# A change to a kernel

A Trainium2 kernel in raw Bass. Each change is traced through the code before it is run; then its result is given, and at the end why.

## The inputs

From the reference program:

~~~python
kernel_name = 'mk_decoder_postln_d1_seqx_r4_6a3bc6'
~~~

The reference program's inputs, by name, type and shape:

~~~text
x: float32 [64, 128, 256]
ctx_1024: float32 [64, 128, 256]
L0_attn_Wq: float32 [256, 256]
L0_attn_Wk: float32 [256, 256]
L0_attn_Wv: float32 [256, 256]
L0_attn_Wf: float32 [256, 256]
L0_attn_bf: float32 [256]
L0_attn_Wg: float32 [256, 256]
L0_attn_Wout: float32 [256, 256]
L0_attn_gamma: float32 [256]
L0_attn_beta: float32 [256]
L0_xattn_Wq: float32 [256, 256]
L0_xattn_bq: float32 [256]
L0_xattn_Wk: float32 [256, 256]
L0_xattn_bk: float32 [256]
L0_xattn_Wv: float32 [256, 256]
L0_xattn_bv: float32 [256]
L0_xattn_Wo: float32 [256, 256]
L0_xattn_bo: float32 [256]
L0_ffn_w_gate: float32 [768, 256]
L0_ffn_w_up: float32 [768, 256]
L0_ffn_w_down: float32 [256, 768]
~~~

## The kernel

This version passes the check below. Parts that the changes do not touch are left out, as marked.

~~~python
from contextlib import ExitStack
import concourse.bass as bass
from concourse import mybir
ALU = mybir.AluOpType
ACT = mybir.ActivationFunctionType
AX = mybir.AxisListType
F32 = mybir.dt.float32
F16 = mybir.dt.float16
BF16 = mybir.dt.bfloat16
I16 = mybir.dt.int16
U16 = mybir.dt.uint16
RMAX = bass.bass_isa.ReduceOp.max
P = 128
B, S, D = 64, 128, 256
# ... lines 15 to 18 left out
FF = 768
FC = FF // P
# ... lines 21 to 25 left out
QMAX = 32767.0
TINY = 1e-12
SIG_TOP = 65535.0 / 65536.0
class Chain:
    def __init__(self, eng, sem, start=0):
        self.eng, self.sem, self.start, self.n = eng, sem, start, 0
    def did(self, ins):
        ins.then_inc(self.sem, 1)
        self.n += 1
    def wait(self):
        self.eng.wait_ge(self.sem, self.start + self.n)
# ... lines 37 to 42 left out
def recurrence_block(nc, t, w, x_d, o_d):
# ... lines 44 to 46 left out
    NR = 4
# ... lines 48 to 56 left out
    with ExitStack() as ctx:
        def sb(name, shape, dt=F32):
            return ctx.enter_context(nc.sbuf_tensor(name, shape, dt))
        def sem(name):
            return ctx.enter_context(nc.semaphore(name))
        def bank(name):
            return ctx.enter_context(nc.psum_tensor(name, [P, 512], F32))
# ... lines 64 to 107 left out
        X = [bank(f"rec_x{i}") for i in range(4)]
        W = F + E
        WX, WU, WD = 4, 2 * FC * KC // 4, KC * FC // 4
        loaded = [sem(f"rec_loaded{i}") for i in range(2)]
        stored = [sem(f"rec_stored{i}") for i in range(2)]
# ... lines 113 to 132 left out
        with nc.Block() as block:
            @block.sync
            def _(sp):
# ... lines 136 to 140 left out
                def store(pair, slot):
                    sp.wait_ge(q["out_ready"], pair + 1)
                    sp.dma_start(o_d[bass.ds(2 * pair, 1)].rearrange("b t d -> (b t) d"), o[:, slot, 0:D]).then_inc(stored[slot], 16)
                    for chunk in range(NC):
                        sp.dma_start(o_d[bass.ds(2 * pair + 1, 1), rows(chunk)].rearrange("b t d -> (b t) d"),
                                     o[rows(place(1, chunk)), slot, D:]).then_inc(stored[slot], 16)
# ... lines 147 to 182 left out
            def _(pool):
                G = nc.gpsimd
# ... lines 185 to 240 left out
            def _(pe):
                T = nc.tensor
# ... lines 243 to 309 left out
                def across_half(n, part):
# ... lines 311 to 315 left out
                    for hd in range(part * HH, (part + 1) * HH):
                        for b in range(2):
                            at = slice(b * D + hd * HD, b * D + (hd + 1) * HD)
                            src, dst = halves[b], halves[1 - b]
# ... lines 320 to 322 left out
                def across_quarter(n, part):
# ... lines 324 to 326 left out
                    for hd in range(part * HH, (part + 1) * HH):
                        for b in range(2):
                            at = slice(b * D + hd * HD, b * D + (hd + 1) * HD)
                            for chunk in (0, 2):
                                src, dst = rows(place(b, chunk)), rows(place(b, chunk + 1))
# ... lines 332 to 334 left out
                def weights():
# ... lines 336 to 342 left out
                    up = [raw_ff[:, a, c_, kc * P:(kc + 1) * P] for kc in range(KC) for a in range(2) for c_ in range(FC)]
# ... lines 344 to 418 left out
            def _(act):
                A = nc.scalar
                A.preload_act_table_set("natural_log_exp_and_others")
                def turned(p):
                    act.wait_ge(q["x_made"], p + 1)
                    A.activation(xT.rearrange("p k n -> p (k n)"), F[0][:], ACT.Copy).then_inc(q["xT_ready"], 1)
                def step(p, s, before, front, back):
# ... lines 426 to 438 left out
                    for m in range(2):
                        A.activation(qm[:, s, :, m], F[1].rearrange("p (k n) -> p k n", k=KC), ACT.Copy,
                                     scale=parity[:, m:m + 1]).then_inc(q["q_ready"], 1)
# ... lines 442 to 444 left out
                    for k in range(NE):
                        act.wait_ge(q["e_made"], NE * p + k + 1)
                        for asks, r in USES[k]:
                            out = um[:, s, r] if asks else e[:, s, r]
                            A.activation(out, E[(s + k) % 2][:], ACT.Exp, bias=hidden[:, asks, r:r + 1] if r < NR else 0.0,
                                         scale=-1.0 if asks else 1.0).then_inc(q["e_ready"], 1)
                        if k == 1 and not (isinstance(p, int) and p == NP - 1):
                            turned(p + 1)
                def weights():
# ... lines 454 to 456 left out
                    for i in range(WU + WD):
                        high = t["w_uh"][:, i * 512:(i + 1) * 512] if i < WU else t["w_dh"][:, (i - WU) * 512:(i - WU + 1) * 512]
# ... lines 459 to 465 left out
            def _(dve):
# ... lines 467 to 532 left out
                            dve.sem_inc(qw["part"], 1)
                    chunks = su.rearrange("p (c n) -> p c n", c=2 * FC)
                    h.did(V.tensor_reduce(t["top_u"][:], chunks, AX.X, ALU.max))
# ... lines 536 to 547 left out
                def weights():
                    for i in range(WU + WD):
                        g = i if i < WU else i - WU
                        high, low = [t[n][:, g * 512:(g + 1) * 512] for n in (("w_uh", "w_ul") if i < WU else ("w_dh", "w_dl"))]
                        dve.wait_ge(qw["high"], i + 1)
                        V.tensor_tensor(low, W[(WX + i) % len(W)][:], high, ALU.subtract).then_inc(qw["split"], 1)
# ... lines 554 to 565 left out
                def split(p):
                    dve.wait_ge(q["h_ready"], p + 1)
                    wait_if(dve, q["e_made"], NE * p)
                    V.tensor_tensor(nlo[:], nl[:], nh[:], ALU.subtract).then_inc(q["n_ready"], 1)
                def weighted(n, s, part):
# ... lines 571 to 575 left out
                    src = e[:, s, 0:NR] if part == 0 else e[:, s, NR:]
# ... lines 577 to 640 left out
def attention_block(nc, t, x_d, ctx_d, o_d):
    NP = B // 2
    NR = 4
    with ExitStack() as ctx:
        def sb(name, shape, dt=F32):
            return ctx.enter_context(nc.sbuf_tensor(name, shape, dt))
        def sem(name):
            return ctx.enter_context(nc.semaphore(name))
        def bank(name):
            return ctx.enter_context(nc.psum_tensor(name, [P, 512], F32))
# ... lines 651 to 683 left out
        X = [bank(f"att_s{i}") for i in range(NR)]
# ... lines 685 to 710 left out
        with nc.Block() as block:
# ... lines 712 to 724 left out
            def _(pe):
                T = nc.tensor
# ... lines 727 to 867 left out
            def _(act):
                A = nc.scalar
# ... lines 870 to 878 left out
                def inverse(n):
# ... lines 880 to 885 left out
                    A.activation(rc[:], ld[:], ACT.Exp, scale=-1.0).then_inc(q["rc_ready"], 1)
                def context(p):
                    act.wait_ge(q["cT_made"], p + 1)
                    A.activation(flat(cT), F[1][:], ACT.Copy).then_inc(q["cT_ready"], 1)
                def step(p, s, before, front, attn, tail):
                    n0 = 2 * p - 2
                    if front:
                        act.wait_ge(q["xT_made"], p + 1)
                        A.activation(flat(xT), F[0][:], ACT.Copy).then_inc(q["xT_ready"], 1)
# ... lines 895 to 898 left out
                        for kc in range(KC):
                            A.activation(ogb[:, kc], F[2][:, kc * 2 * P:(kc + 1) * 2 * P], ACT.Identity,
                                         bias=t["beta"][:, kc:kc + 1], scale=t["gamma"][:, kc:kc + 1]).then_inc(q["ogb_ready"], 1)
                    if tail:
                        inverse(n0 - 1)
                    if attn:
                        act.wait_ge(q["x1T_made"], p)
                        A.activation(flat(x1T), F[0][:], ACT.Copy).then_inc(q["x1T_ready"], 1)
# ... lines 907 to 911 left out
                    if attn:
                        for kc in range(KC):
                            act.wait_ge(q["q_made"], 2 * p - 1 + kc)
                            for m in range(2):
                                A.activation(qm[:, kc, m], F[kc][:, 0:2 * P], ACT.Identity,
                                             bias=t["bq_half"][:, m, kc:kc + 1], scale=t["half"][:, m:m + 1]).then_inc(q["q_ready"], 1)
                    if front:
# ... lines 919 to 921 left out
                        A.activation(th[:], F[2][:], ACT.Tanh, scale=0.5).then_inc(q["th_ready"], 1)
# ... lines 923 to 931 left out
                act.wait_ge(qw["ready"], 1)
                steps(act, step)
            @block.vector
            def _(dve):
                V = nc.vector
                def constants():
# ... lines 938 to 943 left out
                    c.did(V.tensor_reduce(t["half"][:], own.rearrange("p (j m) -> p m j", m=2), AX.X, ALU.add))
# ... lines 945 to 949 left out
                    c.did(V.tensor_scalar(t["half"][:], t["half"][:], 1.0 / HD ** 0.5, None, ALU.mult))
# ... lines 951 to 957 left out
                    dve.sem_inc(qw["ready"], 1)
                def maxima(n):
# ... lines 960 to 962 left out
                    for j in range(NR):
# ... lines 964 to 966 left out
                        V.tensor_reduce(mneg[:, 4 * j:4 * j + 4], X[j].rearrange("p (h k) -> p h k", h=4),
                                        AX.X, ALU.max, negate=True).then_inc(q["s_taken"], 1)
# ... lines 969 to 973 left out
                def att(n):
                    dve.wait_ge(q["rc_ready"], n + 1)
                    V.tensor_tensor(attT.rearrange("p k n -> p (k n)"), NUM, rc[:], ALU.mult).then_inc(q["att_ready"], 1)
                def residual(n, s, b, pair):
# ... lines 978 to 980 left out
                    V.tensor_tensor(res2[:, b], BA[:, 0:D], x1b[:, s, b], ALU.add).then_inc(q["res2_ready"], 1)
                def stats2(n, b):
# ... lines 983 to 988 left out
                    V.tensor_scalar(mv_2[:, b, 1:2], mv_2[:, b, 1:2], EPS, None, ALU.add).then_inc(q["var_2"], 1)
                def apply2(n, b):
                    dve.wait_ge(q["rstd_2"], n + 1)
                    x2 = t["x2"][:, bass.ds(n, 1), :].rearrange("p a d -> p (a d)")
                    V.tensor_scalar(x2, res2[:, b], mv_2[:, b, 0:1], rs_2[:, b:b + 1], ALU.subtract, ALU.mult).then_inc(q["x2_ready"], 1)
                    dve.wait_ge(q["x2_ready"], n + 1)
                    V.tensor_reduce(t["x2_top"][:, bass.ds(n, 1)], x2, AX.X, ALU.max, apply_absolute_value=True)
                def stats(src, st, mv, var, chain, p):
# ... lines 997 to 1003 left out
                    V.tensor_scalar(mv[:, :, 1], mv[:, :, 1], EPS, None, ALU.add).then_inc(var, 1)
                def apply(src, mv, rs, rstd, out, ready, p):
                    dve.wait_ge(rstd, p + 1)
                    for b in range(2):
                        V.tensor_scalar(out[:, b], src[:, b], mv[:, b, 0:1], rs[:, b:b + 1],
                                        ALU.subtract, ALU.mult).then_inc(ready, 1)
                def stats_o(p, s, before):
                    dve.wait_ge(a_loaded[s], 48 * (before + 1))
# ... lines 1012 to 1019 left out
                def step(p, s, before, front, attn, tail):
# ... lines 1021 to 1031 left out
                    if front:
                        dve.wait_ge(q["th_ready"], p + 1)
                        V.scalar_tensor_tensor(sg[:], th[:], 1.0, F[2][:], ALU.add, ALU.mult).then_inc(q["sg_ready"], 1)
# ... lines 1035 to 1037 left out
                        V.tensor_tensor(yT.rearrange("p k n -> p (k n)"), sg[:], ogb.rearrange("p k n -> p (k n)"),
                                        ALU.mult).then_inc(q["y_ready"], 1)
# ... lines 1040 to 1047 left out
                    if front:
                        dve.wait_ge(q["wout_made"], p + 1)
                        wait_if(dve, q["x1_ready"], 2 * p)
                        V.tensor_tensor(res1.rearrange("p b d -> p (b d)"), xs[:, s].rearrange("p b d -> p (b d)"),
                                        F[2][:], ALU.add).then_inc(q["res1_ready"], 1)
# ... lines 1053 to 1068 left out
            def _(pool):
                G = nc.gpsimd
                def power(var, v, mv, rs, rstd):
                    pool.wait_ge(var, v)
                    G.tensor_tensor(rs, mv, t["half_pow"][:, 0:rs.shape[1]], ALU.pow).then_inc(rstd, 1)
                def step(p, s, before, front, attn, tail):
# ... lines 1075 to 1079 left out
                    if front:
                        power(q["var_1"], p + 1, mv_1[:, :, 1], rs_1[:], q["rstd_1"])
                        pool.wait_ge(q["x1_ready"], 2 * p + 2)
                        if tail:
                            pool.wait_ge(q["res2_ready"], n0)
                        G.tensor_tensor(x1b[:, s], x1[:], t["bo"][:].unsqueeze(1).to_broadcast([P, 2, D]),
                                        ALU.add).then_inc(q["x1b_ready"], 1)
                    if attn:
# ... lines 1088 to 1094 stand in the diff
    HC = FC // 2
    NG = 2 * NT
    W = HC * TOK
    I_MULT = 65536.0
    with ExitStack() as ctx:
        def sb(name, shape, dt=F32):
            return ctx.enter_context(nc.sbuf_tensor(name, shape, dt))
        def sem(name):
            return ctx.enter_context(nc.semaphore(name))
        top = sb("ff_top", [P, 2 * FC, NT])
        topg = sb("ff_topg", [P, NG])
        topr = sb("ff_topr", [P, 2 * FC])
        top1 = sb("ff_top1", [P, 2])
        topa = sb("ff_topa", [P, 2])
        sc = sb("ff_scales", [P, 16])
        cf = sb("ff_coef", [P, 2 * FC])
        peak = sb("ff_peak", [1, 1])
        ones_row = sb("ff_ones_row", [1, P])
        S_X, R_X, S_U, S_G, R_U, R_G, S_2, R_2, K_2, S_UO, R_O, K_O, K_Y, K_US = range(14)
        def one(i):
            return sc[:, i:i + 1]
# ... lines 1116 to 1119 left out
        whole = sb("ff_whole", [P, 2, 2, W], I16)
        with ExitStack() as c2:
            fixed_u = c2.enter_context(nc.sbuf_tensor("s2_other", [P, 2, W], U16))
        fixed_i = sb("s3_other", [P, 2, W], I16)
        src = sb("ff_in", [P, 2, W])
        ob = sb("ff_out", [P, 2, 2, W])
        with ExitStack() as c3:
            xq = c3.enter_context(nc.sbuf_tensor("ff_xq", [P, NT, 2, KC, TOK], F16))
        src2 = sb("ff_in2", [P, 2, W])
        srcs = (src, src2)
        whole4 = sb("s4_whole", [P, 2, 2, W], I16)
        hi = sb("s4_high", [P, 2, 2, W], F16)
        lo = sb("s4_low", [P, 2, 2, W], F16)
        y = sb("s4_y", [P, 2, BT * D])
        on = sb("s4_out", [P, 2, BT, D])
        st = sb("s4_st", [P, 2, BT, 6])
        mv = sb("s4_mv", [P, 2, BT, 2])
        rs = sb("s4_rs", [P, 2, BT])
# ... lines 1138 to 1149 stand in the diff
            return t[name][:, ((kc * 2 + a) * FC + c) * P:((kc * 2 + a) * FC + c + 1) * P]
        def chunk_products(T, bank_, a, c, tile, done):
            terms = [(wp, xp, kc) for kc in range(KC) for wp, xp in (("w_uh", 0), ("w_uh", 1), ("w_ul", 0))]
            for i, (wp, xp, kc) in enumerate(terms):
                m = T.matmul(bank_[:], weights(wp, kc, a, c), tile[:, xp, kc],
                             start=(i == 0), stop=(i == len(terms) - 1))
            m.then_inc(done, 1)
        def xq_tile(n):
            return xq[:, bass.ds(n, 1)].rearrange("p a h k n -> p (a h) k n")
        with nc.Block() as block:
            @block.sync
            def _(sp):
                for u in range(2):
# ... lines 1163 to 1168 stand in the diff
                def load(n, u, s):
                    sp.dma_start(srcs[u][:, s], part(g_d, n, s)).then_inc(loaded[u][s], 16)
# ... lines 1171 to 1180 stand in the diff
                        sp.wait_ge(stored[u][s], 16 * (NT // 2))
# ... lines 1182 to 1188 stand in the diff
                    for u in range(2):
                        for s in range(2):
                            sp.wait_ge(q["fixed"], 2 + 2 * (NT + 2 + 2 * j + u) + s + 1)
                            load(2 * j + u + 4, u, s)
                            store(u_d, NT + 2 + 2 * j + u, 2 * j + u + 2, u, s)
                for u in range(2):
                    for s in range(2):
                        sp.wait_ge(stored[u][s], 16 * (NT - 1))
                def fetch(p, n, u):
                    for s in range(2):
                        sp.wait_ge(q4["whole"], 2 * (p - 2) + s + 1)
                        sp.dma_start(ob[:, u, s], part(u_d, n, s)).then_inc(loaded4[u][s], 16)
                def give(p, n, u):
                    sp.wait_ge(q4["outs"], BT + BT * (p + 1))
                    sp.dma_start(out_d[bass.ds(n * BT, BT)].rearrange("b t d -> t b d"), on[:, u]).then_inc(stored4[u], 16)
# ... lines 1204 to 1208 left out
                with sp.Fori(0, NT // 2 - 3) as j:
# ... lines 1210 to 1212 left out
                for p in range(NT - 4, NT):
                    give(p, p - 2, p % 2)
                for u in range(2):
                    sp.wait_ge(stored4[u], 16 + 8 * NT)
            @block.scalar
# ... lines 1218 to 1223 stand in the diff
                def high(n, s):
                    act.wait_ge(q1["whole"], n + 1)
                    act.wait_ge(q1["turned"], 2 * n + 1)
                    A.activation(xh[:, s], xi[:, s], ACT.Copy).then_inc(q1["high"], 1)
                def keep(n):
                    for h in range(2):
# ... lines 1230 to 1280 stand in the diff
                    for s in range(2):
                        act.wait_ge(q4["whole"], 2 * p + s + 1)
                        act.wait_ge(q4["made"], 2 * p + 2)
                        A.activation(hi[:, u, s], whole4[:, u, s], ACT.Copy).then_inc(q4["high"], 1)
                def normed(p, u, before):
                    act.wait_ge(stored4[u], 16 * (before + 1))
                    act.wait_ge(q4["shift"], p + 1)
                    for b in range(BT):
                        A.activation(on[:, u, b], y[:, u, b * D:(b + 1) * D], ACT.Identity, bias=nb[:, u, b:b + 1],
                                     scale=rs[:, u, b:b + 1]).then_inc(q4["outs"], 1)
                high4(0, 0)
                high4(1, 1)
                with act.Fori(0, NT // 2 - 1) as j:
# ... lines 1294 to 1299 left out
            def _(pe):
                T = nc.tensor
                pe.sem_inc(q1["turned"], 4)
                pe.sem_inc(q4["made"], 4)
                def turn(n, s):
                    pe.wait_ge(q1["low"], n + 1)
                    for h, x in ((0, xh), (1, xl)):
                        pe.wait_ge(q1["kept"], 2 * n + h + 1)
                        for kc in range(KC):
                            for b in range(BT):
                                m = T.transpose(turnb[h][:, (kc * BT + b) * P:(kc * BT + b + 1) * P],
                                                x[:, s, b * D + kc * P:b * D + (kc + 1) * P], t["ident_h"][:])
                        m.then_inc(q1["turned"], 1)
# ... lines 1313 to 1321 stand in the diff
                T.matmul(banks[1][:, 0:1], ones_row[:], peak[:], start=True, stop=True).then_inc(q1["row"], 1)
                turn(0, 0)
                with pe.Fori(0, NT // 2 - 1) as j:
                    for u in range(2):
                        turn(2 * j + u + 1, (u + 1) % 2)
                        products(2 * j + u)
# ... lines 1328 to 1348 stand in the diff
                    for s in range(2):
                        for xp, ready, wps in ((hi, "high", ("w_dh", "w_dl")), (lo, "low", ("w_dh",))):
                            pe.wait_ge(q4[ready], 2 * p + s + 1)
                            pe.sem_inc(q["seen"], 1)
                            for b in range(BT):
                                out = banks[2 * u + b // 2][:, b % 2 * D:(b % 2 + 1) * D]
                                for k in range(HC):
                                    at = slice(k * TOK + b * S, k * TOK + (b + 1) * S)
                                    col = slice((s * HC + k) * D, (s * HC + k + 1) * D)
                                    for i, wp in enumerate(wps):
                                        m = T.matmul(out, xp[:, u, s, at], t[wp][:, col],
                                                     start=(s == 0 and xp is hi and b % 2 == 0 and k == 0 and i == 0),
                                                     stop=(s == 1 and xp is lo and k == HC - 1), skip_group_check=True)
                                if s == 1 and xp is lo and b % 2 == 1:
                                    m.then_inc(q4["made"], 1)
                with pe.Fori(0, NT // 2) as j:
                    for u in range(2):
                        down(2 * j + u, u)
            @block.gpsimd
# ... lines 1368 to 1385 stand in the diff
                    G.tensor_tensor(rs[:, u], mv[:, u, :, 1], t["half_pow"][:, 0:BT], ALU.pow).then_inc(q4["rstd"], 1)
                with pool.Fori(0, NT // 2) as j:
                    for u in range(2):
                        power(2 * j + u, u)
            @block.vector
            def _(dve):
                V = nc.vector
                v = Chain(dve, q["chain"])
                dve.sem_inc(q["maxed"], 4)
                dve.sem_inc(q4["summed"], 4)
                def all_parts(k):
                    v.wait()
                    dve.sem_inc(q["part"], 1)
                    dve.wait_ge(q["all"], k)
                v.did(V.memset(ones_row[:], 1.0))
                v.did(V.tensor_reduce(top1[:, 0:1], t["x2_top"][:], AX.X, ALU.max))
                v.wait()
                dve.sem_inc(q1["peak"], 1)
                dve.wait_ge(q1["row"], 1)
                v.did(V.tensor_reduce(peak[:], banks[0][0:1, 0:P], AX.X, ALU.max))
                v.wait()
                dve.sem_inc(q1["peak"], 1)
                dve.wait_ge(q1["row"], 2)
                v.did(V.tensor_scalar(one(S_X), banks[1][:, 0:1], 1.0 / QMAX, TINY, ALU.mult, ALU.max))
                v.wait()
                v.did(V.reciprocal(one(R_X), one(S_X)))
                v.wait()
                dve.sem_inc(q1["maxed"], 6)
                def integers(n, s):
                    V.tensor_scalar(xi[:, s], t["x2"][:, bass.ds(n * BT, BT), :].rearrange("p b d -> p (b d)"),
                                    one(R_X), None, ALU.mult).then_inc(q1["whole"], 1)
                def rest(n, s):
# ... lines 1418 to 1431 stand in the diff
                rest(0, 0)
                rest(1, 1)
                with dve.Fori(0, (NT - 2) // 2) as j:
                    for u in range(2):
# ... lines 1436 to 1459 stand in the diff
                    V.tensor_tensor(ob[:, u, s], whole[:, u, s], other[:, s], ALU.mult).then_inc(q["prod"], 1)
                def largest(m, k, u, s):
# ... lines 1462 to 1471 stand in the diff
                    for s in range(2):
                        dve.wait_ge(q["rounded"], m * FC + (s + 1) * HC)
                        dve.wait_ge(stored[u][s], 16 * (stores + 1))
# ... lines 1475 to 1486 stand in the diff
                v.wait()
                v.did(V.reciprocal(one(R_2), one(S_2)))
                v.wait()
                v.did(V.tensor_scalar(one(K_2), one(R_2), one(S_G), 1.0 / I_MULT, ALU.mult, ALU.mult))
                v.wait()
                dve.sem_inc(q["ready"], 1)
                v.did(V.tensor_scalar(one(K_US), one(S_U), one(S_2), None, ALU.mult))
                for u in range(2):
                    sweep3(NT + u, u, u, NT // 2 - 1)
                with dve.Fori(0, NT // 2 - 1) as j:
                    for u in range(2):
# ... lines 1498 to 1504 stand in the diff
                v.wait()
                v.did(V.reciprocal(one(R_O), one(S_UO)))
                v.wait()
                v.did(V.tensor_scalar(one(K_O), one(K_US), one(R_O), None, ALU.mult))
                v.did(V.tensor_scalar(one(K_Y), one(S_UO), t["top_d"][:], None, ALU.mult))
                v.wait()
                PER = 2 * BT
                def integers4(u, s):
                    V.tensor_scalar(whole4[:, u, s], ob[:, u, s], one(K_O), None, ALU.mult).then_inc(q4["whole"], 1)
                def rest4(p, u):
                    for s in range(2):
                        dve.wait_ge(q4["high"], 2 * p + s + 1)
                        V.tensor_tensor(lo[:, u, s], whole4[:, u, s], hi[:, u, s], ALU.subtract).then_inc(q4["low"], 1)
                def summed(p, n, u):
                    wait_if(dve, q4["outs"], BT * p)
                    for i in range(2):
                        dve.wait_ge(q4["made"], 4 + 2 * p + i + 1)
                        V.scalar_tensor_tensor(y[:, u, i * 2 * D:(i + 1) * 2 * D], banks[2 * u + i][:], one(K_Y),
                                               t["x2"][:, bass.ds(n * BT + 2 * i, 2), :].rearrange("p b d -> p (b d)"),
                                               ALU.mult, ALU.add).then_inc(q4["summed"], 1)
                def stats(p, u):
# ... lines 1526 to 1534 left out
                    V.tensor_scalar(mv[:, u, :, 1], mv[:, u, :, 1], EPS, None, ALU.add).then_inc(q4["var"], 1)
                def shift(p, u):
                    dve.wait_ge(q4["rstd"], p + 1)
                    V.scalar_tensor_tensor(nb[:, u], mv[:, u, :, 0], -1.0, rs[:, u], ALU.mult,
                                           ALU.mult).then_inc(q4["shift"], 1)
                def step4(p, n, u, before, ahead=True):
                    summed(p, n, u)
                    if ahead:
                        for s in range(2):
                            dve.wait_ge(loaded4[u][s], 16 * (before + 1))
# ... lines 1545 to 1556 left out
                with dve.Fori(0, NT // 2 - 2) as j:
                    for u in range(2):
                        step4(2 * j + u + 2, 2 * j + u, u, j + 1)
                step4(NT - 2, NT - 4, 0, 0, ahead=False)
                step4(NT - 1, NT - 3, 1, 0, ahead=False)
def decoder_layer(nc, x_d, ctx_d, w, out_d):
    with ExitStack() as ctx:
        def sb(name, shape, dt=F32):
            return ctx.enter_context(nc.sbuf_tensor(name, shape, dt))
# ... lines 1566 to 1571 stand in the diff
            "ident": sb("ident", [P, P]), "ident_b": sb("ident_b", [P, P], BF16), "ident_h": sb("ident_h", [P, P], F16),
            "half_pow": sb("half_pow", [P, 4]), "stats_seen": stats_seen,
            "w_uh": sb("w_uh", [P, KC * 2 * FC * P], F16), "w_ul": sb("w_ul", [P, KC * 2 * FC * P], F16),
            "w_dh": sb("w_dh", [P, FC * D], F16), "w_dl": sb("w_dl", [P, FC * D], F16),
            "top_u": sb("top_u", [P, 2 * FC]), "top_d": sb("top_d", [P, 1]),
            "x2": sb("x2", [P, B, D]), "x2_top": sb("x2_top", [P, B]),
        }
        with ExitStack() as early:
            def se(name, shape, dt=F32):
                return early.enter_context(nc.sbuf_tensor(name, shape, dt))
            t.update({
                "half": se("half", [P, 2]), "bq_half": se("bq_half", [P, 2, KC]), "ones_half": se("ones_half", [P, 2, 2 * HD]),
# ... lines 1584 to 1587 left out
                "w_x": se("w_x", [P, 4, KC, D]),
                "gamma": se("gamma", [P, KC]), "beta": se("beta", [P, KC]),
                "bq": se("bq", [P, KC]), "bk": se("bk", [P, KC]),
                "bv": se("bv", [P, D]), "bo": se("bo", [P, D]),
                "v_half": se("v_half", [P, 2, 2, HH, 6 * HD]),
                "raw_ff": se("raw_ff", [P, 2, FC, D]), "raw_down": se("raw_down", [P, KC, FF]),
# ... lines 1594 to 1600 stand in the diff
    "xq": "L0_xattn_Wq", "bq": "L0_xattn_bq", "xk": "L0_xattn_Wk", "bk": "L0_xattn_bk",
    "xv": "L0_xattn_Wv", "bv": "L0_xattn_bv", "xo": "L0_xattn_Wo", "bo": "L0_xattn_bo",
    "gate": "L0_ffn_w_gate", "up": "L0_ffn_w_up", "down": "L0_ffn_w_down",
}
def kernel(**inputs):
    import numpy as np
# ... lines 1607 to 1610 left out
    for short, name in {"x": "x", "ctx": "ctx_1024", **NAMES}.items():
        a = np.ascontiguousarray(inputs[name])
        arrays[f"in_{short}"] = a
        aps[short] = nc.dram_tensor(f"in_{short}", a.shape, mybir.dt.from_np(a.dtype), kind="ExternalInput").ap()
    out = nc.dram_tensor("out_0", (B, S, D), F32, kind="ExternalOutput").ap()
# ... lines 1616 to 1618 left out
~~~

## The check

Each version is built for the chip and then run in the instruction-level simulator with its race detector on. The run must end, and the outputs must be finite and agree with the reference within bounds. A version can fail by a data race, a semaphore race, a deadlock, NaN or inf, wrong values, a read of memory that it has not written, or a refusal by the build. The simulator fills memory that was never written with NaN and refuses most reads of bytes that still belong to an earlier tile.

## Change 1, to the kernel above

~~~diff
--- before.py
+++ after.py
@@ -1088,7 +1088,7 @@
                         power(q["var_2"], n0 + 1, mv_2[:, 0, 1:2], rs_2[:, 0:1], q["rstd_2"])
                 power(q["var_o"], 1, mv_o[:, :, 1], rs_o[:], q["rstd_o"])
                 steps(pool, step)
-def feedforward_block(nc, t, g_d, u_d, out_d):
+def feedforward_block(nc, t, r_d, g_d, u_d, out_d):
     TOK = 512
     NT = B * S // TOK
     BT = TOK // S
@@ -1138,12 +1138,14 @@
         nb = sb("s4_nb", [P, 2, BT])
         banks = [ctx.enter_context(nc.psum_tensor(f"ff_bank{i}", [P, 512], F32)) for i in range(6)]
         turnb = [ctx.enter_context(nc.psum_tensor(f"ff_turn{i}", [P, 1024], F16)) for i in range(2)]
-        q1 = {n: sem("s1_" + n) for n in "peak row whole high low turned kept made maxed".split()}
+        q1 = {n: sem("s1_" + n) for n in "peak row whole high low turned kept made maxed held".split()}
         q = {n: sem("ff_" + n) for n in "chain part all ready made rounded sourced fixed prod maxed seen".split()}
         q4 = {n: sem("s4_" + n) for n in "whole high low made summed var rstd shift outs chain".split()}
         stored, loaded, loaded4 = ([[sem(f"ff_{n}{u}{s}") for s in range(2)] for u in range(2)]
                                    for n in ("stored", "loaded", "fetched"))
         stored4 = [sem(f"s4_stored{u}") for u in range(2)]
+        raw_out = [[sem(f"raw_out{u}{s}") for s in range(2)] for u in range(2)]
+        raw_in = [sem(f"raw_in{s}") for s in range(2)]
         def part(d, n, s):
             return d[bass.ds(n, 1), :, s * W:(s + 1) * W].rearrange("a p n -> (a p) n")
         def weights(name, kc, a, c):
@@ -1163,6 +1165,16 @@
                     sp.sem_inc(stored4[u], 16)
                     for s in range(2):
                         sp.sem_inc(stored[u][s], 16)
+                        sp.sem_inc(raw_out[u][s], 16)
+                def keep_raw(n, u, s):
+                    sp.wait_ge(q1["held"], FC + n * FC + (s + 1) * HC)
+                    sp.dma_start(part(r_d, n, s), ob[:, u, s]).then_inc(raw_out[u][s], 16)
+                def fetch_raw(n, s):
+                    sp.dma_start(src[:, s], part(r_d, n, s)).then_inc(raw_in[s], 16)
+                def refill(m, n):
+                    for s in range(2):
+                        sp.wait_ge(q["rounded"], m * FC + (s + 1) * HC)
+                        fetch_raw(n, s)
                 def store(d, m, n, u, s):
                     sp.wait_ge(q["prod"], 4 + 2 * m + s + 1)
                     sp.dma_start(part(d, n, s), ob[:, u, s]).then_inc(stored[u][s], 16)
@@ -1171,10 +1183,29 @@
                 with sp.Fori(0, NT // 2 - 1) as j:
                     for u in range(2):
                         for s in range(2):
+                            keep_raw(2 * j + u, u, s)
+                for s in range(2):
+                    sp.wait_ge(raw_out[0][s], 16 * 3)
+                    fetch_raw(2, s)
+                for u in range(2):
+                    for s in range(2):
+                        keep_raw(NT - 2 + u, u, s)
+                for u in range(2):
+                    for s in range(2):
+                        sp.wait_ge(raw_out[u][s], 16 * (1 + NT // 2))
+                with sp.Fori(0, NT // 2 - 2) as j:
+                    for u in range(2):
+                        refill(2 * j + u, 2 * j + u + 3)
+                        for s in range(2):
                             store(g_d, 2 * j + u, 2 * j + u + 2, u, s)
+                for u in range(2):
+                    refill(NT - 4 + u, (NT - 1 + u) % NT)
+                    for s in range(2):
+                        store(g_d, NT - 4 + u, NT - 2 + u, u, s)
+                refill(NT - 2, 1)
                 for s in range(2):
                     sp.wait_ge(stored[0][s], 16 * 2)
-                    sp.wait_ge(q["fixed"], 2 + 2 * (NT - 1) + s + 1)
+                    sp.wait_ge(q["rounded"], (NT - 1) * FC + (s + 1) * HC)
                     load(2, 0, s)
                 for u in range(2):
                     for s in range(2):
@@ -1182,7 +1213,7 @@
                 for u in range(2):
                     for s in range(2):
                         store(u_d, NT + u, u, u, s)
-                sp.wait_ge(q["made"], (NT + 3) * FC)
+                sp.wait_ge(q["made"], 3 * FC)
                 for s in range(2):
                     load(3, 1, s)
                 with sp.Fori(0, NT // 2 - 2) as j:
@@ -1218,6 +1249,7 @@
             def _(act):
                 A = nc.scalar
                 act.sem_inc(q1["kept"], 2)
+                act.sem_inc(q1["held"], FC)
                 act.sem_inc(q["prod"], 4)
                 act.sem_inc(q["fixed"], 2)
                 act.sem_inc(q4["outs"], BT)
@@ -1230,51 +1262,69 @@
                         act.wait_ge(q1["turned"], 4 + 2 * n + h + 1)
                         A.activation(xq[:, bass.ds(n, 1), h].rearrange("p a k n -> p (a k n)"),
                                      turnb[h][:], ACT.Copy).then_inc(q1["kept"], 1)
+                def hold(n, u, s, before):
+                    act.wait_ge(raw_out[u][s], 16 * (before + 1))
+                    for k in range(HC):
+                        c = s * HC + k
+                        act.wait_ge(q1["made"], n * FC + c + 1)
+                        A.activation(ob[:, u, s, k * TOK:(k + 1) * TOK], banks[c][:], ACT.Copy).then_inc(q1["held"], 1)
                 high(0, 0)
                 high(1, 1)
+                keep(0)
                 with act.Fori(0, (NT - 2) // 2) as j:
                     for u in range(2):
-                        keep(2 * j + u)
+                        keep(2 * j + u + 1)
+                        hold(2 * j + u, u, 0, j)
                         high(2 * j + u + 2, u)
-                keep(NT - 2)
+                        hold(2 * j + u, u, 1, j)
                 keep(NT - 1)
+                for u in range(2):
+                    for s in range(2):
+                        hold(NT - 2 + u, u, s, NT // 2 - 1)
                 A.preload_act_table_set("sigmoid_and_others")
-                def rounds(m, u, s, a):
+                def rounds(m, u, s, a, from_):
                     act.wait_ge(q["prod"], 2 * m + s + 1)
                     for k in range(HC):
                         c = s * HC + k
-                        act.wait_ge(q["made"], m * FC + c + 1)
-                        A.activation(whole[:, u, s, k * TOK:(k + 1) * TOK], banks[c][:], ACT.Copy,
+                        if a == 0:
+                            act.wait_ge(q["made"], (m - NT) * FC + c + 1)
+                        A.activation(whole[:, u, s, k * TOK:(k + 1) * TOK], from_(c, k), ACT.Copy,
                                      scale=cf[:, a * FC + c:a * FC + c + 1]).then_inc(q["rounded"], 1)
-                def sigmoid(m, u, s):
+                def sigmoid(m, u, s, before):
                     act.wait_ge(q["rounded"], m * FC + (s + 1) * HC)
-                    act.wait_ge(q["fixed"], 2 * m + s + 1)
-                    A.activation(src[:, s], whole[:, u, s], ACT.Sigmoid, scale=one(S_G)).then_inc(q["sourced"], 1)
-                def gate(m, u):
-                    for s in range(2):
-                        rounds(m, u, s, 1)
-                        sigmoid(m, u, s)
+                    act.wait_ge(raw_out[u][s], 16 * (1 + NT // 2))
+                    act.wait_ge(stored[u][s], 16 * (before + 1))
+                    act.wait_ge(q["maxed"], 2 * m + s + 1)
+                    A.activation(ob[:, u, s], whole[:, u, s], ACT.Sigmoid, scale=one(S_G)).then_inc(q["sourced"], 1)
+                def gate(m, u, before):
+                    for s in range(2):
+                        act.wait_ge(raw_in[s], 16 * (m + 1))
+                        rounds(m, u, s, 1, lambda c, k: src[:, s, k * TOK:(k + 1) * TOK])
+                        sigmoid(m, u, s, before)
+                def up(m, u, s):
+                    rounds(m, u, s, 0, lambda c, k: banks[c][:])
                 act.wait_ge(q["ready"], 1)
                 with act.Fori(0, NT // 2) as j:
                     for u in range(2):
-                        gate(2 * j + u, u)
+                        gate(2 * j + u, u, j)
+                act.wait_ge(q["ready"], 2)
                 def level(m, s, x):
                     act.wait_ge(q["prod"], 2 + 2 * m + s + 1)
                     act.sem_inc(q["seen"], 1)
                     A.activation(fixed_i[:, s], x, ACT.Copy, scale=one(K_2)).then_inc(q["fixed"], 1)
                 for u in range(2):
                     for s in range(2):
-                        rounds(NT + u, u, s, 0)
+                        up(NT + u, u, s)
                         if u == 1:
                             level(NT + u, s, ob[:, u, s])
                     if u == 0:
-                        act.wait_ge(q["ready"], 2)
+                        act.wait_ge(q["ready"], 3)
                         for s in range(2):
                             level(NT + u, s, ob[:, u, s])
                 with act.Fori(0, NT // 2 - 1) as j:
                     for u in range(2):
                         for s in range(2):
-                            rounds(NT + 2 + 2 * j + u, u, s, 0)
+                            up(NT + 2 + 2 * j + u, u, s)
                             act.wait_ge(loaded[u][s], 16 * (j + 1))
                             level(NT + 2 + 2 * j + u, s, srcs[u][:, s])
                 def high4(p, u):
@@ -1313,9 +1363,10 @@
                 def products(n):
                     pe.wait_ge(q1["kept"], 2 + 2 * n + 2)
                     tile = xq_tile(n)
-                    for k in range(2 * FC):
-                        pe.wait_ge(q1["maxed"], n * 2 * FC + k + 1)
-                        chunk_products(T, banks[k % 6], k // FC, k % FC, tile, q1["made"])
+                    for c in range(FC):
+                        pe.wait_ge(q1["maxed"], n * FC + c + 1)
+                        pe.wait_ge(q1["held"], n * FC + c + 1)
+                        chunk_products(T, banks[c], 1, c, tile, q1["made"])
                 pe.wait_ge(q1["peak"], 1)
                 T.transpose(banks[0][0:1, 0:P], top1[:, 0:1], t["ident"][:]).then_inc(q1["row"], 1)
                 pe.wait_ge(q1["peak"], 2)
@@ -1328,21 +1379,26 @@
                 turn(NT - 1, 1)
                 products(NT - 2)
                 products(NT - 1)
-                def sweep(m, n, a):
+                def up_first(m, n, held):
                     tile = xq_tile(n)
                     for c in range(FC):
-                        pe.wait_ge(q["rounded"], (m - 1) * FC + c + 1)
-                        chunk_products(T, banks[c], a, c, tile, q["made"])
-                first = xq_tile(2)
-                for c in range(FC):
-                    pe.wait_ge(q1["maxed"], NT * 2 * FC + c + 1)
-                    chunk_products(T, banks[c], 1, c, first, q["made"])
+                        pe.wait_ge(q1["maxed"], (NT + m) * FC + c + 1)
+                        if held:
+                            pe.wait_ge(q1["held"], NT * FC + c + 1)
+                        chunk_products(T, banks[c], 0, c, tile, q1["made"])
+                def up_again(n, taken, done):
+                    tile = xq_tile(n)
+                    for c in range(FC):
+                        pe.wait_ge(taken, done * FC + c + 1)
+                        chunk_products(T, banks[c], 0, c, tile, q["made"])
+                up_first(0, 2, True)
                 with pe.Fori(0, NT - 3) as j:
-                    sweep(j + 1, j + 3, 1)
+                    up_first(j + 1, j + 3, False)
                 for n in range(2):
-                    sweep(NT - 2 + n, n, 1)
-                with pe.Fori(0, NT) as j:
-                    sweep(NT + j, j, 0)
+                    up_first(NT - 2 + n, n, False)
+                up_again(0, q1["maxed"], 2 * NT)
+                with pe.Fori(0, NT - 1) as j:
+                    up_again(j + 1, q["rounded"], NT + j)
                 def down(p, u):
                     for i in range(BT // 2):
                         pe.wait_ge(q4["summed"], 2 * p + i + 1)
@@ -1368,18 +1424,20 @@
             def _(pool):
                 G = nc.gpsimd
                 pool.wait_ge(q["part"], 1)
-                nc.gpsimd.partition_all_reduce(topa[:], top1[:], P, RMAX).then_inc(q["all"], 1)
-                def share(m, s):
+                nc.gpsimd.partition_all_reduce(topa[:, 0:1], top1[:, 0:1], P, RMAX).then_inc(q["all"], 1)
+                def share(m, u, s):
                     pool.wait_ge(q["sourced"], 2 * m + s + 1)
                     pool.wait_ge(q["prod"], 2 + 2 * m + s + 1)
                     pool.sem_inc(q["seen"], 1)
-                    G.tensor_scalar(fixed_u[:, s], src[:, s], I_MULT, 0.0, ALU.mult, ALU.add).then_inc(q["fixed"], 1)
-                with pool.Fori(0, NT) as j:
-                    for s in range(2):
-                        share(j, s)
-                pool.wait_ge(q["part"], 2)
-                nc.gpsimd.partition_all_reduce(topa[:, 0:1], top1[:, 0:1], P, RMAX).then_inc(q["all"], 1)
-                pool.wait_ge(q["part"], 3)
+                    G.tensor_scalar(fixed_u[:, s], ob[:, u, s], I_MULT, 0.0, ALU.mult, ALU.add).then_inc(q["fixed"], 1)
+                with pool.Fori(0, NT // 2) as j:
+                    for u in range(2):
+                        for s in range(2):
+                            share(2 * j + u, u, s)
+                for k in (2, 3):
+                    pool.wait_ge(q["part"], k)
+                    nc.gpsimd.partition_all_reduce(topa[:, 0:1], top1[:, 0:1], P, RMAX).then_inc(q["all"], 1)
+                pool.wait_ge(q["part"], 4)
                 nc.gpsimd.partition_all_reduce(topa[:, 0:1], top1[:, 0:1], P, RMAX).then_inc(q["all"], 1)
                 def power(p, u):
                     pool.wait_ge(q4["var"], p + 1)
@@ -1418,14 +1476,16 @@
                     dve.wait_ge(q1["high"], n + 1)
                     dve.wait_ge(q1["turned"], 2 * n + 2)
                     V.tensor_tensor(xl[:, s], xi[:, s], xh[:, s], ALU.subtract).then_inc(q1["low"], 1)
+                def highest(m, a, n, c):
+                    dve.wait_ge(q1["made"], m * FC + c + 1)
+                    V.tensor_reduce(top[:, a * FC + c, bass.ds(n, 1)], banks[c][:], AX.X, ALU.max,
+                                    apply_absolute_value=True).then_inc(q1["maxed"], 1)
                 def maxima(n, u, ahead):
-                    for k in range(2 * FC):
-                        dve.wait_ge(q1["made"], n * 2 * FC + k + 1)
-                        V.tensor_reduce(top[:, k, bass.ds(n, 1)], banks[k % 6][:], AX.X, ALU.max,
-                                        apply_absolute_value=True).then_inc(q1["maxed"], 1)
-                        if ahead and k == 1:
+                    for c in range(FC):
+                        highest(n, 1, n, c)
+                        if ahead and c == 1:
                             integers(n + 2, u)
-                        if ahead and k == 5:
+                        if ahead and c == FC - 1:
                             rest(n + 2, u)
                 integers(0, 0)
                 integers(1, 1)
@@ -1436,24 +1496,34 @@
                         maxima(2 * j + u, u, True)
                 maxima(NT - 2, 0, False)
                 maxima(NT - 1, 1, False)
-                dve.wait_ge(q1["maxed"], 6 + NT * 2 * FC)
-                v.did(V.tensor_reduce(topr[:], top[:], AX.X, ALU.max))
-                v.wait()
-                v.did(V.tensor_tensor(topr[:], topr[:], t["top_u"][:], ALU.mult))
-                v.wait()
-                v.did(V.tensor_reduce(top1[:], topr.rearrange("p (a c) -> p a c", a=2), AX.X, ALU.max))
-                all_parts(1)
-                v.did(V.tensor_scalar(topa[:], topa[:], one(S_X), 1.0 / QMAX, ALU.mult, ALU.mult))
-                v.wait()
-                v.did(V.tensor_scalar(sc[:, S_U:S_G + 1], topa[:], TINY, None, ALU.max))
-                v.wait()
-                v.did(V.reciprocal(sc[:, R_U:R_G + 1], sc[:, S_U:S_G + 1]))
-                v.wait()
-                for a in range(2):
-                    v.did(V.tensor_scalar(cf[:, a * FC:(a + 1) * FC], t["top_u"][:, a * FC:(a + 1) * FC],
-                                          one(S_X), one(R_U + a), ALU.mult, ALU.mult))
-                v.wait()
-                dve.sem_inc(q["ready"], 1)
+                def peak_of(a, passes):
+                    half = slice(a * FC, (a + 1) * FC)
+                    dve.wait_ge(q1["maxed"], FC + passes * NT * FC)
+                    v.did(V.tensor_reduce(topr[:, half], top[:, half], AX.X, ALU.max))
+                    v.wait()
+                    v.did(V.tensor_tensor(topr[:, half], topr[:, half], t["top_u"][:, half], ALU.mult))
+                    v.wait()
+                    v.did(V.tensor_reduce(top1[:, 0:1], topr[:, half], AX.X, ALU.max))
+                    v.wait()
+                    dve.sem_inc(q["part"], 1)
+                def scale_of(a, k):
+                    half = slice(a * FC, (a + 1) * FC)
+                    dve.wait_ge(q["all"], k)
+                    v.did(V.tensor_scalar(topa[:, 1:2], topa[:, 0:1], one(S_X), 1.0 / QMAX, ALU.mult, ALU.mult))
+                    v.wait()
+                    v.did(V.tensor_scalar(one(S_U + a), topa[:, 1:2], TINY, None, ALU.max))
+                    v.wait()
+                    v.did(V.reciprocal(one(R_U + a), one(S_U + a)))
+                    v.wait()
+                    v.did(V.tensor_scalar(cf[:, half], t["top_u"][:, half], one(S_X), one(R_U + a), ALU.mult, ALU.mult))
+                    v.wait()
+                    dve.sem_inc(q["ready"], 1)
+                peak_of(1, 1)
+                for c in range(FC):
+                    highest(NT, 0, 2, c)
+                scale_of(1, 1)
+                for c in range(FC):
+                    highest(NT + 1, 0, 3, c)
                 def product(m, u, s, other):
                     dve.wait_ge(q["fixed"], 2 + 2 * m + s + 1)
                     dve.wait_ge(q["maxed"], 2 * m + s + 1)
@@ -1462,10 +1532,18 @@
                     dve.wait_ge(q["prod"], 4 + 2 * m + s + 1)
                     V.tensor_reduce(topg[:, bass.ds(2 * k + s, 1)], ob[:, u, s],
                                     AX.X, ALU.max, apply_absolute_value=True).then_inc(q["maxed"], 1)
-                def sweep2(m, u, stores):
-                    for s in range(2):
-                        dve.wait_ge(stored[u][s], 16 * (stores + 1))
+                def sweep2(m, u, n):
+                    for s in range(2):
                         product(m, u, s, fixed_u)
+                        for c in (2 * s, 2 * s + 1):
+                            highest(NT + m + 2, 0, n, c)
+                    for s in range(2):
+                        largest(m, m, u, s)
+                        highest(NT + m + 2, 0, n, 4 + s)
+                def sweep2_last(m, u, then):
+                    for s in range(2):
+                        product(m, u, s, fixed_u)
+                    then()
                     for s in range(2):
                         largest(m, m, u, s)
                 def sweep3(m, k, u, stores):
@@ -1475,12 +1553,16 @@
                         product(m, u, s, fixed_i)
                     for s in range(2):
                         largest(m, k, u, s)
-                with dve.Fori(0, NT // 2) as j:
-                    for u in range(2):
-                        sweep2(2 * j + u, u, j)
+                with dve.Fori(0, NT // 2 - 2) as j:
+                    for u in range(2):
+                        sweep2(2 * j + u, u, 2 * j + u + 4)
+                for u in range(2):
+                    sweep2(NT - 4 + u, u, u)
+                sweep2_last(NT - 2, 0, lambda: peak_of(0, 2))
+                sweep2_last(NT - 1, 1, lambda: scale_of(0, 2))
                 dve.wait_ge(q["maxed"], 4 + NG)
                 v.did(V.tensor_reduce(top1[:, 0:1], topg[:], AX.X, ALU.max))
-                all_parts(2)
+                all_parts(3)
                 v.did(V.tensor_scalar(topa[:, 1:2], topa[:, 0:1], one(S_G), 1.0 / (I_MULT * QMAX), ALU.mult, ALU.mult))
                 v.wait()
                 v.did(V.tensor_scalar(one(S_2), topa[:, 1:2], TINY, None, ALU.max))
@@ -1498,7 +1580,7 @@
                         sweep3(NT + 2 + 2 * j + u, 2 + 2 * j + u, u, NT // 2 + j)
                 dve.wait_ge(q["maxed"], 4 + 2 * NG)
                 v.did(V.tensor_reduce(top1[:, 0:1], topg[:], AX.X, ALU.max))
-                all_parts(3)
+                all_parts(4)
                 v.did(V.tensor_scalar(topa[:, 1:2], topa[:, 0:1], one(K_US), 1.0 / QMAX, ALU.mult, ALU.mult))
                 v.wait()
                 v.did(V.tensor_scalar(one(S_UO), topa[:, 1:2], TINY, None, ALU.max))
@@ -1566,6 +1648,7 @@
         NT = B * S // 512
         stats_seen = ctx.enter_context(nc.semaphore("stats_seen"))
         o_d = nc.dram_tensor("rec_scratch", (B, S, D), F32).ap()
+        r_d = nc.dram_tensor("raw_scratch", (NT, P, FC * 512), F32).ap()
         g_d = nc.dram_tensor("gate_scratch", (NT, P, FC * 512), F32).ap()
         u_d = nc.dram_tensor("product_scratch", (NT, P, FC * 512), F32).ap()
         t = {
@@ -1594,7 +1677,7 @@
             })
             recurrence_block(nc, t, w, x_d, o_d)
             attention_block(nc, t, x_d, ctx_d, o_d)
-        feedforward_block(nc, t, g_d, u_d, out_d)
+        feedforward_block(nc, t, r_d, g_d, u_d, out_d)
 NAMES = {
     "q": "L0_attn_Wq", "k": "L0_attn_Wk", "v": "L0_attn_Wv", "f": "L0_attn_Wf", "bf": "L0_attn_bf",
     "g": "L0_attn_Wg", "out": "L0_attn_Wout", "gamma": "L0_attn_gamma", "beta": "L0_attn_beta",
~~~

### Trace

1. Hunks in order.
- Signature gains `r_d`.
- New semaphores: `held`, `raw_out[u][s]`, `raw_in[s]`.
- SP gains `keep_raw` (`ob` to `r_d`), `fetch_raw` (`r_d` to `src`), `refill`, a new order, and changed waits before `load(2, 0, s)` and `load(3, 1, s)`.
- ACT gains `hold` (banks to `ob`). `rounds` takes a source, and `sigmoid` writes `ob`. `ready` is now counted to 3.
- PE: `products` makes 6 gate chunks. `up_first` and `up_again` replace `sweep`.
- Pool: `share` reads `ob`, and there is one more all-reduce.
- DVE: `highest`, `peak_of`, `scale_of` and `sweep2_last` are new, and `sweep2` is changed. `all_parts` numbers become 3 and 4.
- The DRAM tensor `raw_scratch` is `(16, P, 3072)` F32.

2. Constants: NT=16, FC=6, HC=3, W=1536, BT=4. Is pass 1 live? PE runs `turn(0)`, then `turn(n+1)`, `products(n)`. ACT runs `high(0)`, `high(1)`, `keep(0)`, then `keep(n+1)`, `hold(n,0)`, `high(n+2)`, `hold(n,1)`. At n=0, `keep(1)` needs turned 7, given by `turn(1)`, which precedes `products(0)`. `hold(0,0)` needs made 3. `high(2)` needs whole 3, which DVE gives after chunk 1. `rest(2)` needs high 3 and comes after DVE's chunk 5. `turn(2)` then has low 3 and kept 5 from `keep(1)`. Nothing circles. On the last trip n=13 takes `keep(14)` and `high(15)`; `turn(15)` feeds `keep(15)`, then come holds 14 and 15. Live throughout.

3. Are banks rewritten too early? In `products(n)`, chunk c waits maxed n*6+c+1 (initially 6) and held n*6+c+1 (initially 6). For n=1, c=0 both ask 7: one reduce and one copy of bank 0. `up_first(0, 2, True)` asks maxed 97+c, the reduce of tile 15, and held 97+c, the hold of tile 15. `up_first(1)` asks maxed 103+c, and its only preceding reader is DVE. `up_again(0)` asks maxed 193+c of the final 198. Later calls ask rounded 97+c onwards, the up rounding of NT. All rewrites follow both readers.

4. Two readers of one bank are another matter. `hold` waits `q1["made"], n * FC + c + 1` and reads `banks[c][:]` on ACT. `highest` waits the same count and reads `banks[c][:]` on DVE. Nothing orders them, and the same increment starts both. The Trainium skill (PSUM) says ScalarE and VectorE reading one bank and quadrant together collide, reads against reads included. On silicon this is a real hazard. Whether the check's race detector counts two reads is not shown by any printed line, and values in a simulator would not change. This remains open.

5. Does `ob` survive its three uses? `hold(n,u,s,j)` waits raw_out 16*(j+1); SP seeds 16 and `keep_raw(n-2)` adds 16. n=0 needs 16, n=2 needs 32, n=15 needs 128. `keep_raw(n)` waits held 6+6n+3(s+1), which is that half. Then `sigmoid` waits raw_out 144 = 16*9, all eight DMAs of the slot. One DMA is in flight per semaphore at a time.

6. DRAM and `src` order. Tile 2 is fetched after raw_out[0][s] reaches 48: the seed, tile 0, tile 2. All other fetches follow waits for 144 on all four. Refills are m=0..11 with tiles 3..14, m=12 with 15, m=13 with 0, m=14 with 1. So gate m=0..15 sees tiles 2..15,0,1, matching the stores and the old order. `refill` waits rounded m*6+3(s+1), the last read of `src[:, s]`, and `gate` waits raw_in 16*(m+1). No overwrite is early.

7. Gate and products in place. `sigmoid(m)` writes `ob` after stored 16*(j+1) (seed plus j stores of that slot) and maxed 2m+s+1, which with 4 seeded is `largest(m-2, s)`. `share` waits sourced 2m+s+1 and prod 2+2m+s+1, meaning `fixed_u` is free. `product` waits fixed 2+2m+s+1, so the share has read `ob` before DVE overwrites it. The removed DVE wait on `stored` is therefore carried by ACT through sourced and fixed. At m=15, `sigmoid` needs stored[1][s]=128, the seed and seven stores (m=1..13), all issued by SP.

8. SP against ACT for a cycle: `refill(m)` for s=1 waits `rounds(m)` at s=1, which follows `sigmoid(m, s=0)`. That needs the store of m-2, issued earlier. raw_in for m came from `refill(m-1)`. The chain moves forward.

9. Maxima of up: `highest(16,0,2)`, `highest(17,0,3)`, then m=0..11 give tiles 4..15 and m=12,13 give tiles 0,1. Chunks go 0,1 | 2,3 | 4 | 5, the order of PE. `top` is fully written. `peak_of(1,1)` waits 102 and `peak_of(0,2)` waits 198, exactly the totals.

10. Scales and reductions. `peak_of(1)` raises part to 1, and pool gives all 1. `peak_of(0)` raises part to 2 during m=14. Pool reaches it after `share(15)`, whose inputs need only `product(14)` and `largest(13)`, both issued. DVE waits all 2 after `product(15)`, so no cycle. `topa[:, 0:1]` is rewritten only after the chained part increment. `ready` is 1 after `cf` gate, 2 after `cf` up, 3 after K_2, and ACT waits 1, 2, 3 in those places. `S_U + a` and `R_U + a` hit indices 2,3 and 4,5.

11. Aliasing. `src2` and its followers share space with `xq`: 12288 bytes over 4096-byte tiles covers tiles 0..2. The last reader is `up_again`, and `made` at 3*FC = 18 ends exactly tile 2. `load(2, 0, s)` waits rounded 93 and 96, the last read of `src`, and stored 32, tile 2 of `g_d`. `whole` is still first written after ready 1. The lines declaring xi, xh, xl are left out. `src` and `ob` now live in pass 1; `whole` plus `fixed_u` occupy 18432 bytes before them, so they overlap only if the hidden buffers are larger than that.

12. Third phase: `level(16)` reads `ob[:, 0]`, left by m=14, tile 0; `level(17)` reads `ob[:, 1]` from m=15, tile 1. `rounds(m, a=0)` waits made (m-16)*6+c+1, the new numbering. Stored 128 for `sweep3` matches seed plus seven. Operands are legal: pool touches SBUF only, and the new DMAs touch only `ob`, `src` and DRAM.

13. Weighing: every count, tile index and reuse closes. The riskiest new access is the ACT copy of `banks[c]` beside the DVE reduce of the same bank. PE's rewrite is closed by `pe.wait_ge(q1["held"], n * FC + c + 1)`; the read beside a read is not closed. The forecast is a pass, with a bank conflict as the main alternative.

Verdict before the run: it passes the check (chance of passing: 66 in 100).

### Result

The version failed with a data race.

~~~text
PsumBankConflict: PSUM bank conflict (core 0): DVE READ(ff_bank0) and the earlier Activation READ(ff_bank0) both use PSUM bank 0, partitions 0-31, and nothing orders them: the earlier instruction is Activation instruction #1460 and engine DVE is only synchronized with Activation instructions through #1457.
Prior Instruction I-7160 : ACT Activation wait:S[s1_made]>=R[Activation_tmp_7157] out=[dt.float32@ff_out_set:[[6144, 128], [1, 512]]] in=[dt.float32@ff_bank0_set:[[512, 128], [1, 512]], 0, 1, 0] func=ActivationFunctionType.Copy  update:S[s1_held]++1
Current Instruction I-8649 : DVE TensorReduce out=[dt.float32@ff_top_set:R[DVE_tmp_8654][[192, 128], [1, 1]]] in=[dt.float32@ff_bank0_set:[[512, 128], [1, 512]]] op=AluOpType.max axis=AxisListType.X apply_absolute_value=True  update:S[s1_maxed]++1
~~~

## Trying a fix

Step 4 found it: the DVE TensorReduce of `highest` and the ACT copy of `hold` both read `ff_bank0` behind `s1_made`, with DVE synchronized only through Activation #1457, not #1460. In `maxima`, DVE needs the copy's `held` count before reducing; up-pass `highest` calls have no `hold`.

~~~diff
--- before.py
+++ after.py
@@ -1483,4 +1483,5 @@
                 def maxima(n, u, ahead):
                     for c in range(FC):
+                        dve.wait_ge(q1["held"], FC + n * FC + c + 1)
                         highest(n, 1, n, c)
                         if ahead and c == 1:
~~~

With the seed of 6, `FC + n * FC + c + 1` is reached by exactly the copy of chunk c of tile n. The risk is a cycle: chunks 0 and 1 need `hold(n, 0)`, which precedes `high(n + 2)`; `integers(n + 2)` then frees `high(n + 2)`, and `hold(n, 1)` follows before chunks 3 to 5. The last count is 102, the total. A second fault in the later passes could still appear. Chance of passing: 85 in 100.

The patched version passed the check.

The pass confirms that this order was missing: one `held` wait in `maxima` puts each DVE reduce of the gate pass behind the ACT copy of its chunk. It cures the fault, though the patched version was not run on a chip. The patch gives up any start of a chunk's reduce before its copy, and so ties it to the `raw_out` wait of `hold`. The reverse order, a `maxed` wait in `hold` at FC + n*FC + c + 1, would also serve; no run tested it.

## Why change 1 failed

Two engines must be ordered on one PSUM bank and quadrant even when both only read. The check reports this, and the Trainium skill's PSUM page agrees. Before the change, DVE was the first pass's only printed reader of these banks, after PE's `made`. A chip can meet this fault: for streams of such reads that overlap in time, that page reports `PSUM_COLLISION` in 20 of 20 executes, and colliding readers mostly get wrong data. This kernel on a chip: not run.

The trace in hindsight. Step 4 found the pair but left the verdict open: "Whether the check's race detector counts two reads is not shown by any printed line". That is true of the lines printed before the run, but the step had already called the hazard real on silicon, and the check fails a version for a data race. The open point should have weighed more against a pass.

Step 13 repeats that "the read beside a read is not closed" and still forecasts a pass. Step 3's counts hold (97 + c, 103 + c, 193 + c), but they only protect the readers against PE's rewrite. What was missing could be seen before the run: `hold` and `highest` have identical `made` waits and neither waits for the other.

To carry over. When a change lets a second engine access a PSUM bank and quadrant, reads included, look for an order between the two accesses, either by a direct wait or through a third engine. A common producer count, plus the writer waiting for both, leaves ScalarE and VectorE reads free to collide.
